# A change to a kernel

A Trainium2 kernel in raw Bass. Each change is traced through the code before it is run; then its result is given, and at the end why.

## The inputs

From the reference program:

~~~python
kernel_name = 'mk_decoder_preln_d1_seqx_r4_25f238'
~~~

The reference program's inputs, by name, type and shape:

~~~text
x: float32 [16, 128, 512]
ctx_2048: float32 [16, 128, 512]
mask_BxS2_bk0: bool [16, 128]
L0_attn_Wq: float32 [512, 512]
L0_attn_bq: float32 [512]
L0_attn_Wk: float32 [512, 512]
L0_attn_bk: float32 [512]
L0_attn_Wv: float32 [512, 512]
L0_attn_bv: float32 [512]
L0_attn_Wo: float32 [512, 512]
L0_attn_bo: float32 [512]
L0_attn_alibi_slopes: float32 [16]
L0_ffn_gate_w: float32 [512, 1536]
L0_ffn_up_w: float32 [512, 1536]
L0_ffn_down_w: float32 [1536, 512]
L0_ffn_gate_scale: float32 [1536]
L0_ffn_up_scale: float32 [1536]
L0_ffn_down_scale: float32 [512]
~~~

## The kernel

This version passes the check below. Parts that the changes do not touch are left out, as marked.

~~~python
from contextlib import ExitStack
import concourse.bass as bass
from concourse import mybir
B, S, D, H, F = 16, 128, 512, 16, 1536
HD = D // H
P = 128
KT = D // P
GT = 4
G = B // GT
TG = GT * S
HG = H // 4
FT = F // P
EPS = 1e-5
CAP = 30.0
X_SCALE = float(D) ** -0.5
NEG = 1e30
UNBOUNDED = 3e38
EXPONENT_BITS = 0x7F800000
MIN_NORMAL = 2.0 ** -6
ROUNDER = 1.5 * 2.0 ** 20
OVERFLOWS = 2.0 ** 128 / 464.0
ALU = mybir.AluOpType
ACT = mybir.ActivationFunctionType
AX = mybir.AxisListType
F32 = mybir.dt.float32
F32R = mybir.dt.float32r
U32 = mybir.dt.uint32
I32 = mybir.dt.int32
U8 = mybir.dt.uint8
Q_BANK, K_BANK, S_BANK, C_BANK, E_BANK = 0, 1, 2, 6, 7
T2_BANK, RO_BANK, XS_BANK, PT_BANK = 2, 3, 4, 5
F_BANK = 5
Q_BUFS = 6
SLABS = 3 * FT
GU_SLABS = 2 * FT
PLACES = (4, 5, 10, 11, 0, 1, 6, 7, 2, 3, 8, 9)
DOWN_FIRST = 8
ROUNDED = ((0, 2, 1, 2), (4, 4, 0, 2)) + ((4, 3, 0, 2),) * (G - 2)
FLAGGED = ((0, 0, 1, 1), (4, 5, 0, 2)) + ((3, 5, 0, 2),) * (G - 2)
PREPARED = ((2, 1, 1, 2), (4, 4, 0, 2)) + ((4, 3, 0, 2),) * (G - 2)
FIRST, REST, ALL = slice(0, P), slice(P, D), slice(0, D)
W_PARTS = ((0, FIRST), (1, FIRST), (0, REST), (1, REST), (2, ALL), (3, ALL))
V_PART, WO_PART = 4, 5
def slabs_at(table, g, hg):
    first = sum(map(sum, table[:g])) + sum(table[g][:hg])
    return range(first, first + table[g][hg])
def slabs_after(table):
    return range(sum(map(sum, table)), SLABS)
def build(nc, x, memT, mem, mask, wT, small, bo, gate_w, up_w, down_w, down_s, out):
    quantized = nc.dram_tensor("quantized", [SLABS, P, 512], F32).ap()
    with ExitStack() as ctx:
        def sb(name, shape, dt, where=ctx):
            return where.enter_context(nc.sbuf_tensor(name, shape, dt))
        def sem(name):
            return ctx.enter_context(nc.semaphore(name))
        bank = [ctx.enter_context(nc.psum_tensor(f"bank{n}", [P, 512], F32)) for n in range(8)]
        x_res = sb("x_res", [P, B, D], F32)
        xn2 = sb("xn2", [P, GT, D], F32)
        identity = sb("identity", [P, P], F32)
        bn = [sb(f"bn{n}", [P, GT, 6], F32) for n in range(2)]
        mv = [sb(f"mv{n}", [P, GT, 2], F32) for n in range(2)]
        var_eps = [sb(f"var_eps{n}", [P, GT], F32) for n in range(2)]
        rstd = [sb(f"rstd{n}", [P, GT], F32) for n in range(2)]
        minus_half = sb("minus_half", [P, GT], F32)
        shift = sb("shift", [P, GT], F32)
        bv_hi = sb("bv_hi", [P, KT], F32R)
        bv_lo = sb("bv_lo", [P, KT], F32R)
        small_c = sb("small_c", [P, 4 * HG + 2 * FT], F32)
        bq_c, bk_c, bv_c, slope_p = (small_c[:, n * HG:(n + 1) * HG] for n in range(4))
        gate_c, up_c = (small_c[:, 4 * HG + n * FT:4 * HG + (n + 1) * FT] for n in range(2))
        half_gate = sb("half_gate", [P, FT], F32)
        fuse_c = sb("fuse_c", [P, FT], F32)
        ones = sb("ones", [P, P], F32)
        sums_to = sb("sums_to", [P, GT, HD], F32)
        rec = sb("rec", [P, S], F32)
        flags = sb("flags", [P, GU_SLABS], F32)
        flag = sb("flag", [P, 1], F32)
        valid = sb("valid", [P, GT], F32)
        x_bias = sb("x_bias", [P, 2], F32)
        x_den = sb("x_den", [P, 2], F32)
        x_rec = sb("x_rec", [P, 2], F32)
        x_w = sb("x_w", [P, 2], F32)
        part_i = sb("part_i", [P, 1], I32)
        bits_i = sb("bits_i", [P, 2], I32)
        odd = sb("odd", [P, 2], F32)
        even = sb("even", [P, 2], F32)
        minus_odd = sb("minus_odd", [P, 1], F32)
        slope_lo = sb("slope_lo", [P, HG], F32)
        slope_part = sb("slope_part", [P, HG], F32)
        in_left = sb("in_left", [P, HG], F32)
        in_right = sb("in_right", [P, HG], F32)
        slope_hi = sb("slope_hi", [P, HG], F32R)
        place_n = sb("place_n", [P, S], F32)
        R_WO, R_XT, R_CT, R_END = 12288, 16384, 20480, 24576
        reduced = sb("reduced", [P, R_END], F32R)
        w_hi = reduced[:, 0:6144].rearrange("p (m k n) -> p m k n", m=3, k=KT)
        w_lo = reduced[:, 6144:12288].rearrange("p (m k n) -> p m k n", m=3, k=KT)
        wo_hi = reduced[:, R_WO:R_WO + 2048].rearrange("p (k n) -> p k n", k=KT)
        wo_lo = reduced[:, R_WO + 2048:R_XT].rearrange("p (k n) -> p k n", k=KT)
        xT_hi = reduced[:, R_XT:R_XT + 2048].rearrange("p (k n) -> p k n", k=KT)
        xT_lo = reduced[:, R_XT + 2048:R_CT].rearrange("p (k n) -> p k n", k=KT)
# ... lines 102 to 107 left out
        with att:
# ... lines 109 to 116 left out
            ctxT = sb("ctxT", [P, TG], F32, att)
            q_w = sb("q_w", [P, Q_BUFS, 512], F32, att)
            q_m = sb("q_m", [P, 2, 512], F32, att)
            q_j = sb("q_j", [P, 2, 512], F32, att)
# ... lines 121 to 139 left out
        x_group_loaded = [sem(f"x_group_loaded{g}") for g in range(G)]
        raw_loaded = [sem(f"raw_loaded{n}") for n in range(len(W_PARTS))]
        small_loaded, bo_loaded, mask_loaded = sem("small_loaded"), sem("bo_loaded"), sem("mask_loaded")
        first_rstd = sem("first_rstd")
# ... lines 144 to 161 left out
        xs_ready, xs_exped, xs_weight = sem("xs_ready"), sem("xs_exped"), sem("xs_weight")
        q_loaded = [sem(f"q_loaded{n}") for n in range(Q_BUFS)]
        q_stored = [sem(f"q_stored{n}") for n in range(Q_BUFS)]
        q_step, q_prepared, q_sum, q_rounded = sem("q_step"), sem("q_prepared"), sem("q_sum"), sem("q_rounded")
        q_over, q_flag, q_flagged, flag_summed = sem("q_over"), sem("q_flag"), sem("q_flagged"), sem("flag_summed")
# ... lines 167 to 174 left out
        def wait_filled(e, item):
            b, n = seat[item]
            e.wait_ge(filled[b], n + 1)
            return bank[b]
        def wait_drained(e, item):
            b, n = seat[item]
            e.wait_ge(drained[b], n + 1)
        def drain_sem(item):
            return drained[seat[item][0]]
        def token_tile(g, i):
            return x_res[:, g * GT + i, :]
        def wait_rounded(e, n):
            if n < GU_SLABS:
                e.wait_ge(q_rounded, n + 1)
            else:
                e.wait_ge(q_flagged, n - GU_SLABS + 1)
        def stored(n):
            return q_stored[n % Q_BUFS], 16 * (n // Q_BUFS + 1)
        def lane_two(g):
            return G - 1 + g
        block = ctx.enter_context(nc.Block())
        @block.tensor
        def _(pe):
            def take(item, b):
                seat[item] = (b, seated[b])
                if seated[b]:
                    pe.wait_ge(drained[b], seated[b])
                seated[b] += 1
                return bank[b], filled[b]
            def transposes(dst, src):
                for k in range(KT):
                    ins = pe.transpose(dst[:, k * S:(k + 1) * S], src[:, k * P:(k + 1) * P], identity[:])
                return ins
            def products(dst, pairs):
                for n, (stationary, moving) in enumerate(pairs):
                    ins = pe.matmul(dst, stationary, moving, start=(n == 0), stop=(n == len(pairs) - 1))
                return ins
            def turn_x(g, i, b):
                dst, done = take(("N", g, i), b)
                pe.wait_ge(xn_ready[0], g * GT + i + 1)
                transposes(dst, xn1[:, i, :]).then_inc(done, 1)
            def v_proj(g, i, b):
                wait_drained(pe, ("N", g, i))
                if g == 0:
                    pe.wait_ge(w_lo_made, V_PART + 1)
                dst, done = take(("V", g, i), b)
                t = slice(i * S, (i + 1) * S)
                products(dst[:], [p for k in range(KT) for p in (
                    (xT_hi[:, k, t], w_hi[:, 2, k]), (xT_hi[:, k, t], w_lo[:, 2, k]),
                    (xT_lo[:, k, t], w_hi[:, 2, k]))]).then_inc(done, 1)
            def wo_proj(g, i, b):
                pe.wait_ge(ctx_lo, (g + 1) * HG)
                if g == 0:
                    pe.wait_ge(w_lo_made, WO_PART + 1)
                dst, done = take(("WO", g, i), b)
                t = slice(i * S, (i + 1) * S)
# ... lines 231 to 259 left out
            def scores(g, hg):
                dst = [take(("S", g, hg, j), S_BANK + j) for j in range(4)]
                if g == 0 and hg == 0:
                    pe.wait_ge(bias_made, 2 * HG)
                for j in range(4):
# ... lines 265 to 299 left out
            def cross(g, k, readout=RO_BANK):
                if 0 <= k - 3 < GT:
                    i = k - 3
                    dst, done = take(("RO", g, i), readout)
                    wait_drained(pe, ("PT", g, i))
                    pe.wait_ge(mem_loaded[i], 16 * (g + 1))
                    pe.matmul(dst[:], x_pT[:, i % 2, :], mem_sb[:, i, :], start=True, stop=True).then_inc(done, 1)
                if 0 <= k - 2 < GT:
                    i = k - 2
                    dst, done = take(("PT", g, i), PT_BANK)
                    pe.wait_ge(xs_exped, g * GT + i + 1)
                    pe.transpose(dst[:, 0:S], x_sc[:, i % 2, :], identity[:]).then_inc(done, 1)
                if 0 <= k - 1 < GT:
                    i = k - 1
                    dst, done = take(("XS", g, i), XS_BANK)
                    wait_drained(pe, ("T2", g, i))
                    pe.wait_ge(memT_loaded[i], 16 * (g + 1))
                    products(dst[:, 0:S], [(x2T[:, k_, :], memT_sb[:, i, k_, :]) for k_ in range(KT)]).then_inc(done, 1)
                if k < GT:
                    dst, done = take(("T2", g, k), T2_BANK)
                    pe.wait_ge(xn_ready[1], g * GT + k + 1)
                    transposes(dst, xn2[:, k, :]).then_inc(done, 1)
            def gate_up(g, f, banks):
                if f == 0:
                    for i in range(GT):
                        wait_drained(pe, ("N", G, i) if g == 0 else ("T3", g, i))
                if g == 0:
                    pe.wait_ge(gu_loaded[f], 16)
                for w, name in ((0, "G"), (1, "U")):
                    dst, done = take((name, g, f), banks[w])
                    products(dst[:], [(gu_w[:, PLACES[f], w, k], part[:, k]) for k in range(KT) for part in x3[g]])\
                        .then_inc(done, 1)
            def turn_x3(g, i, b):
                dst, done = take(("T3", g, i), b)
                pe.wait_ge(xn_ready[1], lane_two(g) * GT + i + 1)
                transposes(dst, xn2[:, i, :]).then_inc(done, 1)
            def down(g, i, b, first=0, last=FT):
                if first == 0:
                    take(("D", g, i), b)
                dst, done = bank[b], filled[b]
                t = slice(i * S, (i + 1) * S)
                for f in range(first, last):
                    if i == 0:
                        pe.wait_ge(f_lo_ready, g * FT + f + 1)
                    if g == 0 and i == 0 and f in (0, DOWN_FIRST):
                        pe.wait_ge(down_loaded if f == 0 else down_late_loaded, 16)
                    for n, part in enumerate((f_hi, f_lo)):
                        ins = pe.matmul(dst[:], part[:, f, t], down_q[:, f], start=(f + n == 0), stop=(f + n == FT))
                if last == FT:
                    ins.then_inc(done, 1)
            def bias_through():
                pe.wait_ge(bv_split, 2)
                pe.wait_ge(w_lo_made, WO_PART + 1)
                dst, done = take(("BO",), PT_BANK)
                products(dst[:], [(part[:, k:k + 1].to_broadcast([P, P]), w[:, k]) for k in range(KT)
                                  for part, w in ((bv_hi, wo_hi), (bv_hi, wo_lo), (bv_lo, wo_hi))]).then_inc(done, 1)
            def flag_sum():
                dst, done = take(("F",), F_BANK)
                pe.wait_ge(flag_summed, 1)
                pe.matmul(dst[:, 0:1], ones[:], flag[:], start=True, stop=True).then_inc(done, 1)
            pe.wait_ge(identity_made, 1)
            for i in range(GT):
                turn_x(0, i, S_BANK + i)
            first_qk("Q")
            first_qk("K")
            for g in range(G):
                scores(g, 0)
                qk_proj("Q", g, 1)
                if g >= 2:
                    cross(g - 2, 2)
                qk_proj("K", g, 1)
                if g >= 2:
                    cross(g - 2, 3)
                for i in range(GT):
                    v_proj(g, i, (C_BANK, E_BANK, Q_BANK, K_BANK)[i])
                    if g == 0 and i == 1:
                        bias_through()
                    if g >= 2 and i != 2:
                        cross(g - 2, (4, 5, None, 6)[i], RO_BANK if i < 3 else Q_BANK)
                context(g, 0)
                scores(g, 1)
                qk_proj("Q", g, 2)
                qk_proj("K", g, 2)
                if g:
                    for i in range(GT):
                        wo_proj(g - 1, i, (C_BANK, E_BANK, Q_BANK, K_BANK)[i])
                context(g, 1)
                scores(g, 2)
                qk_proj("Q", g, 3)
                qk_proj("K", g, 3)
                for i in range(GT):
                    turn_x(g + 1, i, (S_BANK, S_BANK + 1, K_BANK, Q_BANK)[i])
                if g == G - 1:
                    flag_sum()
                context(g, 2)
                scores(g, 3)
                if g < G - 1:
                    qk_proj("Q", g + 1, 0)
                    if g:
                        cross(g - 1, 0)
                    qk_proj("K", g + 1, 0)
                    if g:
                        cross(g - 1, 1)
                    context(g, 3)
            gate_up(0, 0, (0, 1))
            cross(G - 2, 0)
            gate_up(0, 1, (PT_BANK, RO_BANK))
            context(G - 1, 3)
            cross(G - 2, 1)
            for f in range(2, FT):
                pair = ((0, 1), (6, 7))[f % 2]
                gate_up(0, f, pair[::-1] if 4 <= f < 8 else pair)
                if f < 7:
                    cross(G - 2, f)
                else:
                    cross(G - 1, f - 7)
                if 3 <= f < 7:
                    wo_proj(G - 1, f - 3, (6, 0)[f % 2])
            for g in range(G):
                if g:
                    for f in range(FT):
                        gate_up(g, f, (2 * f % 8, (2 * f + 1) % 8))
                if g < G - 1:
                    for i in range(GT):
                        turn_x3(g + 1, i, (2, 0, 1, 5)[i] if g == 0 else i)
                if g == 0:
                    down(0, 0, 6, 0, DOWN_FIRST)
                    cross(G - 1, 5)
                    down(0, 1, 7, 0, DOWN_FIRST)
                    cross(G - 1, 6)
                    down(0, 0, 6, DOWN_FIRST)
                    down(0, 1, 7, DOWN_FIRST)
                    down(0, 2, 2)
                    down(0, 3, 4)
                else:
                    for i in range(GT):
                        down(g, i, 4 + i)
        @block.sync
        def _(sp):
            x_t = x.rearrange("b s d -> s b d")
            def weights(n):
                m, cols = W_PARTS[n]
                sp.dma_start(raw[m].rearrange("p (k n) -> p k n", k=KT)[:, :, cols],
                             wT[m].rearrange("(k p) n -> p k n", p=P)[:, :, cols]).then_inc(raw_loaded[n], 16)
            for i in range(GT):
                sp.dma_start(x_res[:, i, :], x_t[:, i, :]).then_inc(x_first_loaded[i], 16)
            sp.dma_start(small_c[:], small).then_inc(small_loaded, 16)
            weights(0)
            weights(1)
            weights(2)
            weights(3)
            weights(V_PART)
            sp.dma_start(bo_b[:], bo.partition_broadcast(P)).then_inc(bo_loaded, 16)
            weights(WO_PART)
            sp.dma_start(mask_u8[:].rearrange("p b s -> p (b s)"), mask.partition_broadcast(P)).then_inc(mask_loaded, 16)
            def load_slab(n):
                if n >= SLABS:
                    return
                dst = q_w[:, n % Q_BUFS, :]
                if n >= Q_BUFS:
                    sp.wait_ge(*stored(n - Q_BUFS))
                    sp.wait_ge(q_over, n - Q_BUFS + 1)
                if n < GU_SLABS:
                    src = (gate_w, up_w)[n % 2].rearrange("(k p) (f m) -> f p k m", p=P, m=P)[n // 2]
                    sp.dma_start(dst.rearrange("p (k m) -> p k m", k=KT), src).then_inc(q_loaded[n % Q_BUFS], 16)
                else:
                    src = down_w.rearrange("(f p) n -> f p n", p=P)[n - GU_SLABS]
                    sp.dma_start(dst, src).then_inc(q_loaded[n % Q_BUFS], 16)
            def store_slab(n):
                wait_rounded(sp, n)
                sp.dma_start(quantized[n], q_w[:, n % Q_BUFS, :]).then_inc(q_stored[n % Q_BUFS], 16)
            def load_memT(g, i):
                if g:
                    wait_filled(sp, ("XS", g - 1, i))
                else:
                    sp.wait_ge(w_lo_made, WO_PART + 1)
                sp.dma_start(memT_sb[:, i], memT[g * GT + i].rearrange("(k p) m -> p k m", p=P)).then_inc(memT_loaded[i], 16)
            def load_mem(g, i):
                if g:
                    wait_filled(sp, ("RO", g - 1, i))
                sp.dma_start(mem_sb[:, i, :], mem[g * GT + i]).then_inc(mem_loaded[i], 16)
            def load_gate_up(f):
                for n in (2 * f, 2 * f + 1):
                    sp.wait_ge(*stored(n))
                sp.dma_start(gu_w[:, PLACES[f]].rearrange("p w k n -> p w (k n)").bitcast(F32),
                             quantized[2 * f:2 * f + 2].rearrange("w p n -> p w n")).then_inc(gu_loaded[f], 16)
            for m in range(G - 1):
                sp.wait_ge(w_lo_made, m + 3)
                sp.dma_start(x_res[:, GT * (m + 1):GT * (m + 2), :], x_t[:, GT * (m + 1):GT * (m + 2), :])\
                    .then_inc(x_group_loaded[m + 1], 16)
            for n in range(Q_BUFS):
                load_slab(n)
            def slab_steps(slabs):
                for n in slabs:
                    store_slab(n)
                    load_slab(n + Q_BUFS)
            for g in range(G):
                for hg in range(HG):
                    slabs = slabs_at(ROUNDED, g, hg)
                    if hg == 0 and g == G - 1:
                        slab_steps(slabs[:2])
                        slabs = slabs[2:]
                        wait_filled(sp, ("V", g, GT - 1))
                        for f in range(4):
                            load_gate_up(f)
                    if hg == (0 if g == G - 1 else 1) and g:
                        for i in range(GT):
                            load_memT(g - 1, i)
                        for i in range(GT):
                            load_mem(g - 1, i)
                    if g == G - 1 and hg == 3:
                        wait_filled(sp, ("K", g, HG - 1))
                        for f in range(4, FT):
                            load_gate_up(f)
                    slab_steps(slabs)
            slab_steps(slabs_after(ROUNDED))
            for i in range(GT):
                load_memT(G - 1, i)
            for i in range(GT):
                load_mem(G - 1, i)
            for n in range(SLABS - Q_BUFS, SLABS):
                sp.wait_ge(*stored(n))
            wait_filled(sp, ("WO", G - 1, GT - 1))
            sp.dma_start(down_q[:, 0:DOWN_FIRST].bitcast(F32),
                         quantized[GU_SLABS:GU_SLABS + DOWN_FIRST].rearrange("f p n -> p f n")).then_inc(down_loaded, 16)
            wait_filled(sp, ("XS", G - 1, GT - 1))
            sp.dma_start(down_c[:], down_s.partition_broadcast(P)).then_inc(down_c_loaded, 16)
            wait_filled(sp, ("U", 0, FT - 1))
            sp.dma_start(down_q[:, DOWN_FIRST:].bitcast(F32),
                         quantized[GU_SLABS + DOWN_FIRST:].rearrange("f p n -> p f n")).then_inc(down_late_loaded, 16)
            for t in range(B):
                sp.wait_ge(y_ready, t + 1)
                sp.dma_start(out[t], y_sb[:, t % 2, :]).then_inc(y_stored[t % 2], 16)
            sp.wait_ge(y_stored[0], 16 * B // 2)
            sp.wait_ge(y_stored[1], 16 * B // 2)
        @block.gpsimd
        def _(pool):
            pool.memset(identity[:], 0.0).then_inc(consts_made, 1)
            pool.memset(ones[:], 1.0).then_inc(consts_made, 1)
            pool.memset(minus_half[:], -0.5).then_inc(consts_made, 1)
            pool.memset(sums_to[:], 0.0).then_inc(consts_made, 1)
            pool.iota(part_i[:], pattern=[[0, 1]], base=0, channel_multiplier=1).then_inc(part_made, 1)
            pool.iota(place_n[:], pattern=[[1, S]], base=0, channel_multiplier=0,
                      allow_small_or_imprecise_dtypes=True).then_inc(place_made, 1)
            pool.wait_ge(consts_made, 4)
            pool.affine_select(out=identity[:], in_=identity[:], compare_op=ALU.not_equal, fill=1.0,
                               base=0, pattern=[[-1, P]], channel_multiplier=1).then_inc(identity_made, 1)
            for i in range(GT):
                pool.memset(sums_to[:, i, i * HD // GT:(i + 1) * HD // GT], 1.0).then_inc(sums_to_made, 1)
            def norm_scale(lane, n):
                added = n + (1 if lane else GT)
                pool.wait_ge(var_ready[lane], n * GT + GT)
                pool.tensor_scalar(var_eps[lane][:], mv[lane][:, :, 1], EPS, 1.0, ALU.add, ALU.mult)\
                    .then_inc(eps_added[lane], 1)
                pool.wait_ge(eps_added[lane], added)
                pool.tensor_tensor(rstd[lane][:], var_eps[lane][:], minus_half[:], ALU.pow).then_inc(rstd_ready[lane], 1)
            def low_part(g, hg):
                m = g * HG + hg
                pool.wait_ge(ctx_hi, m + 1)
                pool.tensor_tensor(cT_lo[:, hg, :], ctxT[:], cT_hi[:, hg, :].bitcast(F32), ALU.subtract)\
                    .then_inc(ctx_lo, 1)
            def causal(g, hg):
                for j in range(4):
                    pool.wait_ge(exped, (g * HG + hg) * 4 + j + 1)
                    pool.affine_select(out=probs[:, j], in_=probs[:, j], compare_op=ALU.is_ge, fill=0.0,
                                       base=0, pattern=[[0, GT], [1, S]], channel_multiplier=-1).then_inc(masked, 1)
            def round_slabs(slabs):
                for n in slabs:
                    w, m = q_w[:, n % Q_BUFS, :], q_m[:, n % 2, :]
                    pool.wait_ge(q_prepared, n + 1)
                    pool.tensor_tensor(w, w, m, ALU.add).then_inc(q_sum, 1)
                    pool.wait_ge(q_sum, n + 1)
                    pool.tensor_tensor(w, w, m, ALU.subtract).then_inc(q_rounded, 1)
            def flag_slabs(slabs):
                for n in slabs:
                    if n >= GU_SLABS:
                        w = q_w[:, n % Q_BUFS, :]
                        pool.wait_ge(q_flag, n + 1)
                        pool.tensor_tensor(w, w, q_j[:, n % 2, :], ALU.add).then_inc(q_flagged, 1)
            def add_bo(g, i):
                pool.wait_ge(xn_ready[0], (g + 1) * GT)
                if g == 0:
                    wait_drained(pool, ("BO",))
                pool.tensor_tensor(token_tile(g, i), token_tile(g, i), bo_b[:], ALU.add).then_inc(bo_added, 1)
            pool.wait_ge(bits_cast, 1)
            pool.tensor_scalar(even[:], odd[:], -1.0, 1.0, ALU.mult, ALU.add).then_inc(slope_step, 1)
            pool.tensor_scalar(minus_odd[:], odd[:, 0:1], -1.0, 1.0, ALU.mult, ALU.mult).then_inc(slope_step, 1)
            for i in range(GT):
                pool.wait_ge(eps_added[0], i + 1)
                pool.tensor_tensor(rstd[0][:, i:i + 1], var_eps[0][:, i:i + 1], minus_half[:, i:i + 1], ALU.pow)\
                    .then_inc(first_rstd, 1)
            pool.wait_ge(small_loaded, 16)
            pool.tensor_scalar(slope_hi[:], slope_p[:], 1.0, 1.0, ALU.mult, ALU.mult).then_inc(slope_step, 1)
            pool.wait_ge(slope_step, 3)
            pool.tensor_tensor(slope_lo[:], slope_p[:], slope_hi[:].bitcast(F32), ALU.subtract).then_inc(slope_step, 1)
            pool.tensor_scalar(slope_part[:], slope_hi[:].bitcast(F32), even[:, 1:2], 1.0, ALU.mult, ALU.mult)\
                .then_inc(slope_step, 1)
            pool.wait_ge(slope_step, 5)
            pool.tensor_scalar(slope_lo[:], slope_lo[:], odd[:, 1:2], 1.0, ALU.mult, ALU.mult).then_inc(slope_step, 1)
            pool.wait_ge(slope_step, 6)
            pool.tensor_tensor(slope_part[:], slope_part[:], slope_lo[:], ALU.add).then_inc(slope_step, 1)
            pool.wait_ge(slope_step, 7)
            pool.tensor_scalar(in_left[:], slope_part[:], odd[:, 0:1], 1.0, ALU.mult, ALU.mult).then_inc(slope_step, 1)
            pool.tensor_scalar(in_right[:], slope_part[:], even[:, 0:1], 1.0, ALU.mult, ALU.mult).then_inc(slope_step, 1)
            for g in range(G):
                slabs = slabs_at(ROUNDED, g, 0)
                if g:
                    round_slabs(slabs[:1])
                causal(g, 0)
                if g:
                    low_part(g - 1, 3)
                    norm_scale(0, g + 1)
                    for i in range(2):
                        add_bo(g, i)
                    round_slabs(slabs[1:])
                else:
                    for i in range(GT):
                        add_bo(g, i)
                    round_slabs(slabs)
                flag_slabs(slabs_at(FLAGGED, g, 0))
                slabs = slabs_at(ROUNDED, g, 1)
                if g:
                    round_slabs(slabs[:1])
                else:
                    norm_scale(0, g + 1)
                causal(g, 1)
                if g == 0:
                    low_part(g, 0)
                    round_slabs(slabs)
                else:
                    for i in range(2, GT):
                        add_bo(g, i)
                    round_slabs(slabs[1:])
                flag_slabs(slabs_at(FLAGGED, g, 1))
                if g:
                    low_part(g, 0)
                if g:
                    norm_scale(1, g - 1)
                slabs = slabs_at(ROUNDED, g, 2)
                if g:
                    round_slabs(slabs[:1])
                causal(g, 2)
                low_part(g, 1)
                round_slabs(slabs[1:] if g else slabs)
                flag_slabs(slabs_at(FLAGGED, g, 2))
                slabs = slabs_at(ROUNDED, g, 3)
                if g:
                    round_slabs(slabs[:1])
                causal(g, 3)
                low_part(g, 2)
                round_slabs(slabs[1:] if g else slabs)
                flag_slabs(slabs_at(FLAGGED, g, 3))
            def ffn_low(g, f):
                pool.wait_ge(f_hi_ready, g * FT + f + 1)
                pool.tensor_tensor(f_lo[:, f, :], fused[:, f % 2, :], f_hi[:, f, :].bitcast(F32),
                                   ALU.subtract).then_inc(f_lo_ready, 1)
            late, flagged = slabs_after(ROUNDED), slabs_after(FLAGGED)
            ffn_low(0, 0)
            low_part(G - 1, 3)
            ffn_low(0, 1)
            round_slabs(late[:1])
            for f in range(2, FT):
                ffn_low(0, f)
                round_slabs(late[f - 1:f])
                flag_slabs(flagged[f - 2:f - 1])
                if f == 6:
                    norm_scale(1, G - 1)
                if f == 9:
                    norm_scale(1, lane_two(1))
            for g in range(1, G):
                for f in range(FT):
                    ffn_low(g, f)
                    if f == 6 and g < G - 1:
                        norm_scale(1, lane_two(g + 1))
        @block.scalar
        def _(act):
            def weight_high(n):
                m, cols = W_PARTS[n]
                act.wait_ge(raw_loaded[n], 16)
                dst = w_hi[:, m] if m < 3 else wo_hi
                act.activation(dst[:, :, cols], raw[m].rearrange("p (k n) -> p k n", k=KT)[:, :, cols],
                               ACT.Copy).then_inc(w_hi_made, 1)
            def x_high(g, i):
                src = wait_filled(act, ("N", g, i))
                act.activation(xT_hi[:, :, i * S:(i + 1) * S], src[:].rearrange("p (k s) -> p k s", k=KT),
                               ACT.Copy).then_inc(xT_hi_ready, 1)
            def k_out(g, hg):
                src = wait_filled(act, ("K", g, hg))
                act.activation(kT[:], src[:], ACT.Identity, bias=bk_c[:, hg:hg + 1]).then_inc(drain_sem(("K", g, hg)), 1)
            def q_out(g, hg):
                src = wait_filled(act, ("Q", g, hg))
                act.activation(qT[:], src[:], ACT.Identity, bias=bq_c[:, hg:hg + 1]).then_inc(drain_sem(("Q", g, hg)), 1)
            def v_out(g, i):
                src = wait_filled(act, ("V", g, i))
                act.activation(v[:, i, :], src[:], ACT.Copy).then_inc(drain_sem(("V", g, i)), 1)
            def norm_apply(g):
                act.wait_ge(shift_made, 2 + g - 1)
                for i in range(GT):
                    act.activation(xn1[:, i, :], token_tile(g % G, i), ACT.Identity, bias=shift[:, i:i + 1],
                                   scale=rstd[0][:, i:i + 1]).then_inc(xn_ready[0], 1)
            def tanh(g, hg, j):
                src = wait_filled(act, ("S", g, hg, j))
                act.activation(probs[:, j].rearrange("p i s -> p (i s)"), src[:], ACT.Tanh,
                               scale=1.0 / (float(HD) ** 0.5 * CAP)).then_inc(drain_sem(("S", g, hg, j)), 1)
            def exp(g, hg, j):
                wait_drained(act, ("S", g, hg, j))
                act.activation(probs[:, j], probs[:, j], ACT.Exp, scale=CAP).then_inc(exped, 1)
            def context_high(g, hg):
                if g and hg == 0:
                    wait_filled(act, ("WO", g - 1, GT - 1))
                wait_drained(act, ("C", g, hg))
                act.activation(cT_hi[:, hg, :], ctxT[:], ACT.Copy).then_inc(ctx_hi, 1)
            def flag_slabs(slabs):
                for n in slabs:
                    w, over = q_w[:, n % Q_BUFS, :], q_j[:, n % 2, :]
                    act.wait_ge(q_rounded, n + 1)
                    if n - 2 >= GU_SLABS:
                        act.wait_ge(q_flagged, n - 2 - GU_SLABS + 1)
                    act.activation(over, w, ACT.Copy, scale=OVERFLOWS).then_inc(q_over, 1)
                    act.wait_ge(q_over, n + 1)
                    act.activation(over, over, ACT.Copy, scale=0.0,
                                   accum_out=flags[:, n:n + 1] if n < GU_SLABS else None).then_inc(q_flag, 1)
            def cross(g, k):
                if 0 <= k - 2 < GT:
                    i = k - 2
                    src = wait_filled(act, ("PT", g, i))
                    act.activation(x_pT[:, i % 2, :], src[:, 0:S], ACT.Copy).then_inc(drain_sem(("PT", g, i)), 1)
                if 0 <= k - 1 < GT:
                    n = (k - 1) % 2
                    act.wait_ge(xs_ready, g * GT + k)
                    act.activation(x_sc[:, n, :], x_sc[:, n, :], ACT.Exp, bias=x_bias[:, n:n + 1],
                                   accum_out=x_den[:, n:n + 1]).then_inc(xs_exped, 1)
                if k < GT:
                    src = wait_filled(act, ("T2", g, k))
                    act.activation(x2T[:].rearrange("p k s -> p (k s)"), src[:], ACT.Copy)\
                        .then_inc(drain_sem(("T2", g, k)), 1)
            def norm_first(i):
                act.wait_ge(shift_made, i + 1)
                act.activation(xn1[:, i, :], token_tile(0, i), ACT.Identity, bias=shift[:, i:i + 1],
                               scale=rstd[0][:, i:i + 1]).then_inc(xn_ready[0], 1)
# ... lines 740 to 751 left out
            k_out(0, 0)
            weight_high(V_PART)
            for g in range(G):
                flagged = slabs_at(FLAGGED, g, 0)
                for j in range(4):
                    tanh(g, 0, j)
# ... lines 758 to 769 left out
                else:
                    weight_high(WO_PART)
                for i in range(GT):
                    if i < 3:
                        v_out(g, i)
                        if g >= 2 and i < 2:
                            cross(g - 2, 4 + i)
                        flag_slabs(flagged[i:i + 1 if i < 2 else None])
# ... lines 778 to 787 left out
                else:
                    norm_apply(g + 1)
                flag_slabs(slabs_at(FLAGGED, g, 1))
                if g:
                    context_high(g, 0)
# ... lines 793 to 799 left out
                for i in range(GT):
                    x_high(g + 1, i)
                flag_slabs(slabs_at(FLAGGED, g, 2))
                if g < G - 1:
                    for j in range(4):
# ... lines 805 to 813 left out
                    context_high(g, 2)
                    flag_slabs(slabs_at(FLAGGED, g, 3))
            def x3_high(g):
                for i in range(GT):
                    src = wait_filled(act, ("T3", g, i))
                    act.activation(cT_hi[:, :, i * S:(i + 1) * S], src[:].rearrange("p (k s) -> p k s", k=KT),
                                   ACT.Copy).then_inc(x3_hi_ready, 1)
            def gate(g, f):
                src = wait_filled(act, ("G", g, f))
                act.activation(tanh_g[:, f % 2, :], src[:], ACT.Tanh, scale=half_gate[:, f:f + 1]).then_inc(tanh_ready, 1)
            def high(g, f):
                wait_drained(act, ("U", g, f))
                if g == 0 and f == 1:
                    act.wait_ge(bo_added, B)
                if g == 0 and f == 2:
                    wait_filled(act, ("C", G - 1, HG - 1))
                if g == 0 and f == 6:
                    act.wait_ge(ctx_lo, G * HG)
                    for n in range(SLABS - Q_BUFS, SLABS):
                        act.wait_ge(*stored(n))
                if g == 0 and f == FT - 1:
                    wait_filled(act, ("XS", G - 1, GT - 1))
                act.activation(f_hi[:, f, :], fused[:, f % 2, :], ACT.Copy).then_inc(f_hi_ready, 1)
            late = slabs_after(FLAGGED)
            act.wait_ge(fuse_c_made, 3)
            for j in range(4):
# ... lines 840 to 848 left out
            gate(0, 1)
            flag_slabs(slabs_at(FLAGGED, G - 1, 3))
            high(0, 1)
            cross(G - 2, 1)
# ... lines 853 to 873 left out
        def _(dve):
            def norm_stats(lane, n, i, tile):
                dve.bn_stats(bn[lane][:, i, :], tile).then_inc(bn_done[lane], 1)
            def norm_moments(lane, n):
                for i in range(GT):
                    dve.wait_ge(bn_done[lane], n * GT + i + 1)
                    dve.bn_aggr(mv[lane][:, i, :], bn[lane][:, i, :]).then_inc(var_ready[lane], 1)
            def norm_apply(lane, n, g):
                dst = (xn1, xn2)[lane]
                dve.wait_ge(rstd_ready[lane], n + lane)
                for i in range(GT):
                    dve.tensor_scalar(dst[:, i, :], token_tile(g, i), mv[lane][:, i, 0:1], rstd[lane][:, i:i + 1],
                                      ALU.subtract, ALU.mult).then_inc(xn_ready[lane], 1)
            def x_low(g, i):
                dve.wait_ge(xT_hi_ready, g * GT + i + 1)
                b, _ = seat["N", g, i]
                dve.tensor_tensor(xT_lo[:, :, i * S:(i + 1) * S], bank[b][:].rearrange("p (k s) -> p k s", k=KT),
                                  xT_hi[:, :, i * S:(i + 1) * S].bitcast(F32), ALU.subtract)\
                    .then_inc(drain_sem(("N", g, i)), 1)
            def bias_out():
                src = wait_filled(dve, ("BO",))
                dve.wait_ge(bo_loaded, 16)
                dve.tensor_tensor(bo_b[:], src[:], bo_b[:], ALU.add).then_inc(drain_sem(("BO",)), 1)
            def norm_shift(g):
                dve.wait_ge(rstd_ready[0], g)
                dve.tensor_scalar(shift[:], mv[0][:, :, 0], -1.0, None, ALU.mult).then_inc(shift_step, 1)
                dve.wait_ge(shift_step, g - 1)
                dve.tensor_tensor(shift[:], shift[:], rstd[0][:], ALU.mult).then_inc(shift_made, 1)
            def wo_out(g, i):
                src = wait_filled(dve, ("WO", g, i))
                t = token_tile(g, i)
                dve.wait_ge(bo_added, g * GT + i + 1)
                dve.tensor_tensor(t, src[:], t, ALU.add).then_inc(drain_sem(("WO", g, i)), 1)
                wait_drained(dve, ("WO", g, i))
                norm_stats(1, g, i, t)
            def normalize_context(g, hg):
                m = g * HG + hg
                sums = wait_filled(dve, ("E", g, hg))
                dve.reciprocal(rec[:], sums[:, 0:S]).then_inc(drain_sem(("E", g, hg)), 1)
                wait_drained(dve, ("E", g, hg))
                if m:
                    dve.wait_ge(ctx_lo, m)
                for i in range(GT):
                    dve.stream_shuffle(ctxT[:, i * S:(i + 1) * S], rec[:], [i * HD // GT] * HD).then_inc(spread, 1)
                dve.wait_ge(spread, (m + 1) * GT)
                src = wait_filled(dve, ("C", g, hg))
                dve.tensor_tensor(ctxT[:], src[:], ctxT[:], ALU.mult).then_inc(drain_sem(("C", g, hg)), 1)
            def masks(g):
                if g == 0:
                    dve.wait_ge(mask_loaded, 16)
                dve.tensor_copy(mask_cap[:], mask_u8[:, g * GT:(g + 1) * GT, :]).then_inc(mask_step, 1)
                dve.wait_ge(mask_step, g + 1)
                dve.tensor_reduce(valid[:], mask_cap[:], AX.X, ALU.max).then_inc(mask_ready, 1)
                dve.wait_ge(mask_ready, 2 * g + 1)
                dve.tensor_scalar(mask_cap[:], mask_cap[:], UNBOUNDED, -NEG, ALU.mult, ALU.add).then_inc(mask_ready, 1)
            def cross(g, k):
                if 0 <= k - 3 < GT:
                    i = k - 3
                    n = i % 2
                    at = g * GT + i
                    dve.wait_ge(xs_exped, at + 1)
                    dve.reciprocal(x_rec[:, n:n + 1], x_den[:, n:n + 1]).then_inc(xs_weight, 1)
                    dve.wait_ge(xs_weight, 2 * at + 1)
                    dve.tensor_tensor(x_w[:, n:n + 1], x_rec[:, n:n + 1], valid[:, i:i + 1], ALU.mult).then_inc(xs_weight, 1)
                    dve.wait_ge(xs_weight, 2 * at + 2)
                    src = wait_filled(dve, ("RO", g, i))
                    t = token_tile(g, i)
                    dve.scalar_tensor_tensor(t, src[:], x_w[:, n:n + 1], t, ALU.mult, ALU.add)\
                        .then_inc(drain_sem(("RO", g, i)), 1)
                if 0 <= k - 1 < GT:
                    i = k - 1
                    n = i % 2
                    src = wait_filled(dve, ("XS", g, i))
                    dve.wait_ge(mask_ready, 2 * g + 2)
                    dve.scalar_tensor_tensor(x_sc[:, n, :], src[:, 0:S], X_SCALE, mask_cap[:, i, :], ALU.mult,
                                             ALU.min).then_inc(drain_sem(("XS", g, i)), 1)
                    wait_drained(dve, ("XS", g, i))
                    dve.tensor_reduce(x_bias[:, n:n + 1], x_sc[:, n, :], AX.X, ALU.max, negate=True)\
                        .then_inc(xs_ready, 1)
            def prepare_slabs(slabs):
                for n in slabs:
                    w, m = q_w[:, n % Q_BUFS, :], q_m[:, n % 2, :]
                    dve.wait_ge(q_loaded[n % Q_BUFS], 16 * (n // Q_BUFS + 1))
                    if n > 1:
                        dve.wait_ge(q_rounded, n - 1)
                    dve.tensor_scalar(m.bitcast(U32), w.bitcast(U32), EXPONENT_BITS, None, ALU.bitwise_and).then_inc(q_step, 1)
                    dve.wait_ge(q_step, n + 1)
                    dve.tensor_scalar(m, m, MIN_NORMAL, ROUNDER, ALU.max, ALU.mult).then_inc(q_prepared, 1)
            def weight_low(n):
                m, cols = W_PARTS[n]
                dve.wait_ge(w_hi_made, n + 1)
                hi, lo = (w_hi[:, m], w_lo[:, m]) if m < 3 else (wo_hi, wo_lo)
                dve.tensor_tensor(lo[:, :, cols], raw[m].rearrange("p (k n) -> p k n", k=KT)[:, :, cols],
                                  hi[:, :, cols].bitcast(F32), ALU.subtract).then_inc(w_lo_made, 1)
            dve.wait_ge(part_made, 1)
            dve.tensor_scalar(bits_i[:, 0:1], part_i[:], 1, None, ALU.bitwise_and).then_inc(bits_made, 1)
            dve.tensor_scalar(bits_i[:, 1:2], part_i[:], 2, 1, ALU.bitwise_and, ALU.logical_shift_right).then_inc(bits_made, 1)
            dve.wait_ge(bits_made, 2)
            dve.tensor_copy(odd[:], bits_i[:]).then_inc(bits_cast, 1)
            def first_shift(i):
                dve.wait_ge(first_rstd, i + 1)
                dve.tensor_scalar(shift[:, i:i + 1], mv[0][:, i, 0:1], rstd[0][:, i:i + 1], -1.0, ALU.mult, ALU.mult)\
                    .then_inc(shift_made, 1)
            for i in range(GT):
                dve.wait_ge(x_first_loaded[i], 16)
                norm_stats(0, 0, i, token_tile(0, i))
                dve.wait_ge(bn_done[0], i + 1)
                dve.bn_aggr(mv[0][:, i, :], bn[0][:, i, :]).then_inc(var_ready[0], 1)
                dve.wait_ge(var_ready[0], i + 1)
                dve.tensor_scalar(var_eps[0][:, i:i + 1], mv[0][:, i, 1:2], EPS, None, ALU.add).then_inc(eps_added[0], 1)
                if 1 <= i < 3:
                    first_shift(i - 1)
            dve.wait_ge(xn_ready[0], 2)
            for i in range(2, GT):
                dve.wait_ge(first_rstd, i + 1)
                dve.tensor_scalar(xn1[:, i, :], token_tile(0, i), mv[0][:, i, 0:1], rstd[0][:, i:i + 1],
                                  ALU.subtract, ALU.mult).then_inc(xn_ready[0], 1)
            x_low(0, 0)
            x_low(0, 1)
            weight_low(0)
            x_low(0, 2)
            x_low(0, 3)
            weight_low(1)
            dve.wait_ge(slope_step, 9)
            dve.wait_ge(place_made, 1)
            for hg in range(HG):
                dve.tensor_scalar(bias_l[:, hg, :], place_n[:], even[:, 0:1], in_left[:, hg:hg + 1], ALU.mult, ALU.add)\
                    .then_inc(bias_made, 1)
                dve.tensor_scalar(bias_r[:, hg, :], place_n[:], minus_odd[:], in_right[:, hg:hg + 1], ALU.mult, ALU.add)\
                    .then_inc(bias_made, 1)
            for n in range(2, len(W_PARTS)):
                weight_low(n)
            dve.wait_ge(small_loaded, 16)
            dve.tensor_scalar(half_gate[:], gate_c[:], 0.5, None, ALU.mult).then_inc(fuse_c_made, 1)
            dve.tensor_tensor(fuse_c[:], gate_c[:], up_c[:], ALU.mult).then_inc(fuse_c_made, 1)
            dve.tensor_copy(bv_hi[:], bv_c[:]).then_inc(bv_split, 1)
            dve.wait_ge(bv_split, 1)
            dve.tensor_tensor(bv_lo[:], bv_c[:], bv_hi[:].bitcast(F32), ALU.subtract).then_inc(bv_split, 1)
            dve.wait_ge(fuse_c_made, 2)
            dve.tensor_scalar(fuse_c[:], fuse_c[:], 0.5, None, ALU.mult).then_inc(fuse_c_made, 1)
            def next_stats(g):
                if g < G:
                    dve.wait_ge(x_group_loaded[g], 16)
                for i in range(GT):
                    norm_stats(0, g, i, token_tile(g % G, i))
                norm_moments(0, g)
            for g in range(G):
                if g:
                    normalize_context(g - 1, 3)
                slabs = slabs_at(PREPARED, g, 0)
                if g >= 2:
                    cross(g - 2, 2)
                    prepare_slabs(slabs[:1])
                    cross(g - 2, 3)
                    prepare_slabs(slabs[1:2])
                    cross(g - 2, 4)
                    prepare_slabs(slabs[2:3])
                    cross(g - 2, 5)
                    prepare_slabs(slabs[3:])
                    cross(g - 2, 6)
                else:
                    if g == 0:
                        next_stats(1)
                        bias_out()
                    prepare_slabs(slabs)
                if g:
                    masks(g - 1)
                normalize_context(g, 0)
                slabs = slabs_at(PREPARED, g, 1)
                if g == 0:
                    norm_apply(0, 1, 1)
                else:
                    norm_shift(g + 1)
                prepare_slabs(slabs[:1])
                if g:
                    wo_out(g - 1, 0)
                    prepare_slabs(slabs[1:2])
                    wo_out(g - 1, 1)
                    prepare_slabs(slabs[2:])
                    wo_out(g - 1, 2)
                    wo_out(g - 1, 3)
                    norm_moments(1, g - 1)
                if g == G - 1:
                    dve.wait_ge(q_flag, GU_SLABS)
                    dve.tensor_reduce(flag[:], flags[:], AX.X, ALU.add).then_inc(flag_summed, 1)
                normalize_context(g, 1)
                if g:
                    norm_apply(1, g - 1, g - 1)
                prepare_slabs(slabs_at(PREPARED, g, 2))
                if g == G - 1:
                    src = wait_filled(dve, ("F",))
                    dve.tensor_tensor(fuse_c[:], fuse_c[:], src[:, 0:1].to_broadcast([P, FT]), ALU.add)\
                        .then_inc(drain_sem(("F",)), 1)
                    wait_drained(dve, ("F",))
                for i in range(GT):
                    x_low(g + 1, i)
                normalize_context(g, 2)
                slabs = slabs_at(PREPARED, g, 3)
                prepare_slabs(slabs[:1])
                if g < G - 1:
                    next_stats(g + 2)
                    if g:
                        cross(g - 1, 1)
                prepare_slabs(slabs[1:])
            def x3_low(g):
                for i in range(GT):
                    b, _ = seat["T3", g, i]
                    dve.wait_ge(x3_hi_ready, (g - 1) * GT + i + 1)
                    dve.tensor_tensor(cT_lo[:, :, i * S:(i + 1) * S], bank[b][:].rearrange("p (k s) -> p k s", k=KT),
                                      cT_hi[:, :, i * S:(i + 1) * S].bitcast(F32), ALU.subtract)\
                        .then_inc(drain_sem(("T3", g, i)), 1)
            def fuse(g, f):
                at = g * FT + f
                gates, _ = seat["G", g, f]
                dve.wait_ge(tanh_ready, at + 1)
                dve.scalar_tensor_tensor(silu2[:, f % 2, :], tanh_g[:, f % 2, :], 1.0, bank[gates][:], ALU.add, ALU.mult)\
                    .then_inc(drain_sem(("G", g, f)), 1)
                wait_drained(dve, ("G", g, f))
                ups = wait_filled(dve, ("U", g, f))
                if at >= 2:
                    dve.wait_ge(f_lo_ready, at - 1)
                dve.scalar_tensor_tensor(fused[:, f % 2, :], ups[:], fuse_c[:, f:f + 1], silu2[:, f % 2, :],
                                         ALU.mult, ALU.mult).then_inc(drain_sem(("U", g, f)), 1)
            def y_out(g):
                for i in range(GT):
                    src = wait_filled(dve, ("D", g, i))
                    t = g * GT + i
                    if t == 0:
                        dve.wait_ge(down_c_loaded, 16)
                    if t >= 2:
                        dve.wait_ge(y_stored[t % 2], 16 * (t // 2))
                    dve.tensor_tensor(y_sb[:, t % 2, :], src[:], down_c[:], ALU.mult).then_inc(drain_sem(("D", g, i)), 1)
                    wait_drained(dve, ("D", g, i))
                    dve.tensor_tensor(y_sb[:, t % 2, :], y_sb[:, t % 2, :], token_tile(g, i), ALU.add).then_inc(y_ready, 1)
            late = slabs_after(PREPARED)
            fuse(0, 0)
            fuse(0, 1)
            normalize_context(G - 1, 3)
            cross(G - 2, 1)
            for f in range(2, FT):
# ... lines 1114 to 1118 left out
                if 3 <= f < 7:
                    wo_out(G - 1, f - 3)
                prepare_slabs(late[f - 2:f - 1])
                if f == 6:
                    norm_moments(1, G - 1)
# ... lines 1124 to 1151 left out
def kernel(**inputs):
# ... lines 1153 to 1156 left out
    def per_partition(vector):
        return np.ascontiguousarray(vector.reshape(-1, P).T)
# ... lines 1159 to 1174 left out
    args = [nc.dram_tensor(k, v.shape, mybir.dt.from_np(v.dtype), kind="ExternalInput").ap()
            for k, v in arrays.items()]
    out = nc.dram_tensor("out", (B, S, D), F32, kind="ExternalOutput").ap()
# ... lines 1178 to 1181 left out
~~~

## The check

Each version is built for the chip and then run in the instruction-level simulator with its race detector on. The run must end, and the outputs must be finite and agree with the reference within bounds. A version can fail by a data race, a semaphore race, a deadlock, NaN or inf, wrong values, a read of memory that it has not written, or a refusal by the build. The simulator fills memory that was never written with NaN and refuses most reads of bytes that still belong to an earlier tile. The race detector takes semaphore waits and drains, with what follows from them, as order. Queue order serves between TensorE's matmuls and transposes, except in the row-tile case below; on another engine it does not order a compute instruction's write after an earlier compute instruction's read, whatever the distance. It also counts as data races, when nothing orders them, two engines on one PSUM bank and 32-partition quadrant, reads included; two matmuls from different row tiles of one tiling mode into one bank and quadrant; and two Pool instructions in which different Q7 cores both read or both write the same 16 partitions, the cores being counted from each operand's start partition. A wait on an engine's compute instruction covers its earlier compute instructions. Most reads of SBUF or PSUM bytes last written under another tensor's name are refused, padding included.

## Change 1, to the kernel above

~~~diff
--- before.py
+++ after.py
@@ -35,9 +35,9 @@
 GU_SLABS = 2 * FT
 PLACES = (4, 5, 10, 11, 0, 1, 6, 7, 2, 3, 8, 9)
 DOWN_FIRST = 8
-ROUNDED = ((0, 2, 1, 2), (4, 4, 0, 2)) + ((4, 3, 0, 2),) * (G - 2)
-FLAGGED = ((0, 0, 1, 1), (4, 5, 0, 2)) + ((3, 5, 0, 2),) * (G - 2)
-PREPARED = ((2, 1, 1, 2), (4, 4, 0, 2)) + ((4, 3, 0, 2),) * (G - 2)
+ROUNDED = ((4, 1, 1, 2), (4, 4, 0, 2), (3, 3, 0, 2), (2, 3, 0, 2))
+FLAGGED = ((3, 1, 1, 2), (4, 5, 0, 2), (2, 4, 0, 2), (3, 3, 0, 1))
+PREPARED = ((4, 2, 1, 2), (4, 4, 0, 2), (3, 3, 0, 2), (2, 3, 0, 2))
 FIRST, REST, ALL = slice(0, P), slice(P, D), slice(0, D)
 W_PARTS = ((0, FIRST), (1, FIRST), (0, REST), (1, REST), (2, ALL), (3, ALL))
 V_PART, WO_PART = 4, 5
@@ -372,7 +372,7 @@
                     cross(g - 2, 3)
                 for i in range(GT):
                     v_proj(g, i, (C_BANK, E_BANK, Q_BANK, K_BANK)[i])
-                    if g == 0 and i == 1:
+                    if g == 0 and i == 2:
                         bias_through()
                     if g >= 2 and i != 2:
                         cross(g - 2, (4, 5, None, 6)[i], RO_BANK if i < 3 else Q_BANK)
@@ -483,12 +483,12 @@
                     sp.wait_ge(*stored(n))
                 sp.dma_start(gu_w[:, PLACES[f]].rearrange("p w k n -> p w (k n)").bitcast(F32),
                              quantized[2 * f:2 * f + 2].rearrange("w p n -> p w n")).then_inc(gu_loaded[f], 16)
+            for n in range(Q_BUFS):
+                load_slab(n)
             for m in range(G - 1):
                 sp.wait_ge(w_lo_made, m + 3)
                 sp.dma_start(x_res[:, GT * (m + 1):GT * (m + 2), :], x_t[:, GT * (m + 1):GT * (m + 2), :])\
                     .then_inc(x_group_loaded[m + 1], 16)
-            for n in range(Q_BUFS):
-                load_slab(n)
             def slab_steps(slabs):
                 for n in slabs:
                     store_slab(n)
@@ -613,9 +613,9 @@
                         add_bo(g, i)
                     round_slabs(slabs[1:])
                 else:
+                    round_slabs(slabs)
                     for i in range(GT):
                         add_bo(g, i)
-                    round_slabs(slabs)
                 flag_slabs(slabs_at(FLAGGED, g, 0))
                 slabs = slabs_at(ROUNDED, g, 1)
                 if g:
@@ -1001,7 +1001,7 @@
                     .then_inc(bias_made, 1)
                 dve.tensor_scalar(bias_r[:, hg, :], place_n[:], minus_odd[:], in_right[:, hg:hg + 1], ALU.mult, ALU.add)\
                     .then_inc(bias_made, 1)
-            for n in range(2, len(W_PARTS)):
+            for n in range(2, V_PART + 1):
                 weight_low(n)
             dve.wait_ge(small_loaded, 16)
             dve.tensor_scalar(half_gate[:], gate_c[:], 0.5, None, ALU.mult).then_inc(fuse_c_made, 1)
@@ -1032,20 +1032,23 @@
                     prepare_slabs(slabs[3:])
                     cross(g - 2, 6)
                 else:
+                    prepare_slabs(slabs[:2])
+                    if g == 0:
+                        weight_low(WO_PART)
+                    prepare_slabs(slabs[2:])
                     if g == 0:
                         next_stats(1)
                         bias_out()
-                    prepare_slabs(slabs)
                 if g:
                     masks(g - 1)
                 normalize_context(g, 0)
                 slabs = slabs_at(PREPARED, g, 1)
                 if g == 0:
                     norm_apply(0, 1, 1)
+                    prepare_slabs(slabs)
                 else:
                     norm_shift(g + 1)
-                prepare_slabs(slabs[:1])
-                if g:
+                    prepare_slabs(slabs[:1])
                     wo_out(g - 1, 0)
                     prepare_slabs(slabs[1:2])
                     wo_out(g - 1, 1)
~~~

### Trace

1. The hunks in diff order.
 - Tables: `ROUNDED`, `FLAGGED` and `PREPARED` are rewritten. They drive the loops over `q_w`, `q_m`, `q_j` and semaphores `q_prepared`, `q_sum`, `q_rounded`, `q_over`, `q_flag`, `q_flagged`, `q_stored`.
 - PE: `bias_through()` moves from after `v_proj(0, 1)` to after `v_proj(0, 2)`; bank 5 (`PT_BANK`), `w_lo_made`, `bv_split`.
 - Sync: the six first `load_slab` calls move ahead of the three `x_res` group loads.
 - Pool: at g = 0, `round_slabs(slabs)` comes before the four `add_bo(0, i)`.
 - DVE prologue: the `weight_low` loop stops at `V_PART` (n = 2..4).
 - DVE main loop: for g < 2, two slabs are prepared, then `weight_low(WO_PART)` at g = 0, then the rest, then `next_stats(1)` and `bias_out`; at hg = 1 with g = 0 all slabs are prepared after `norm_apply(0, 1, 1)`.

2. Table totals. New `ROUNDED` rows sum to 8, 10, 8, 7 = 33; old ones to 5, 10, 9, 9 = 33. New `FLAGGED`: 7, 11, 8, 7 = 33; old 2, 11, 10, 10 = 33. New `PREPARED`: 9, 10, 8, 7 = 34; old 6, 10, 9, 9 = 34. `SLABS` is 36, so the late tails are still 33..35, 33..35 and 34..35, and the late slices keep their lengths.

3. Cumulative counts at the end of each (g, hg), new tables.
 - Prepared: 4 6 7 9 | 13 17 17 19 | 22 25 25 27 | 29 32 32 34.
 - Rounded: 4 5 6 8 | 12 16 16 18 | 21 24 24 26 | 28 31 31 33.
 - Flagged: 3 4 5 7 | 11 16 16 18 | 20 24 24 26 | 29 32 32 33.
 In the old tables, flagged ran 16 21 21 23 at g = 2 and 26 31 31 33 at g = 3, against rounded 19 22 22 24 and 28 31 31 33. Flagged never passed rounded there. In the new tables it passes at (3, 0), 29 against 28, and at (3, 1), 32 against 31. Step 8 takes that up.

4. PE `bias_through` later. Could bank 5 be seated differently? Its occupant before is ("S", 0, 0, 3) and the next is scores(0, 1); `v_proj` 2 and 3 use banks 0 and 1. The seat order on bank 5 is unchanged. It waits `w_lo_made` 6, which DVE now raises in g = 0 after preparing slabs 0 and 1. Apart from DVE's own `q_step`, `prepare_slabs` for n = 0 and 1 waits only `q_loaded`, since `if n > 1` guards the `q_rounded` wait. `weight_low(5)` waits `w_hi_made` 6 from ACT's `weight_high(WO_PART)`, issued before the v_out loop. DVE then reaches `bias_out`, which waits BO filled. No cycle is seen here; the bodies of `scores` and `qk_proj` are partly left out.

5. Sync order. The first six loads have `n >= Q_BUFS` false, so no wait precedes them, and `q_w` is fresh memory under its own name. The x groups still wait `w_lo_made` 3, 4, 5, all raised by the DVE prologue (n = 0..4). `load_memT(0, i)` still waits `WO_PART + 1` = 6, which remains the last increment. The declarations of `raw` are left out; the printed waits stay matched to the same parts.

6. Slabs at g = 0. Pool runs `causal(0, 0)`, then rounds 0..3. DVE prepares 2 after `q_rounded` 1 and 3 after `q_rounded` 2. ACT flags 0, 1, 2 after v_out 0, 1, 2, needing `q_rounded` 1, 2, 3. Pool then does `add_bo(0, i)`, waiting `xn_ready[0]` 4 and BO drained by `bias_out`, which DVE reaches once slab 3 is prepared. `norm_scale(0, 1)` waits `var_ready[0]` 8 from `next_stats(1)`, earlier in DVE. At hg = 1, DVE prepares 4 and 5; slab 5 needs `q_rounded` 4. The exps of (0, 0) lie in lines left out, so their place before the flags is not shown. Nothing printed closes a loop.

7. Middle trip, (1, 0). DVE prepares 9..12; slab 12 needs `q_rounded` 11 and load 12, which needs `q_over` 7, the last of g = 0's seven flags. Pool rounds 8 before causal and 9..11 after `low_part(0, 3)`, `norm_scale(0, 2)` and two `add_bo`. ACT flags 7..10, needing at most `q_rounded` 11; rounded reaches 12 in this same stage, so supply covers the demand. Pool's own `flag_slabs` is empty here, since it acts only under `if n >= GU_SLABS`, with `GU_SLABS` = 24.

8. Last group, (3, 0). Does Pool wait on a flag for a slab it has not rounded?
 - `slabs_at(ROUNDED, 3, 0)` is range(26, 28). Pool runs `round_slabs(slabs[:1])` (26), causal, low_part, norm_scale, add_bo, `round_slabs(slabs[1:])` (27). `q_rounded` is then 28.
 - Next in Pool's queue is `flag_slabs(slabs_at(FLAGGED, g, 0))`, range(26, 29). For n = 28, which is ≥ 24, it executes `pool.wait_ge(q_flag, n + 1)`, that is 29.
 - `q_flag` rises only in ACT's `flag_slabs`, once per slab in order; its 29th increment belongs to slab 28. Before it ACT does `act.wait_ge(q_rounded, n + 1)`, also 29.
 - `q_rounded` rises only in Pool's `round_slabs`. Slab 28 is the first of `slabs_at(ROUNDED, 3, 1)` = range(28, 31), behind the stuck wait in the same queue.
 Could some other increment fill the gap? The counts are exact, one per slab, and Pool is the sole source of `q_rounded`. The Trainium skill's overview says each engine has its own instruction stream and they meet only through semaphores, so nothing lets Pool pass the wait. Pool waits for ACT, and ACT waits for Pool.

9. Remaining places. (3, 1) would repeat the pattern: flagged range(29, 32) includes slab 31, rounded only at (3, 3). The sync branch at g = 3, `slab_steps(slabs[:2])`, now takes both slabs 26 and 27 and leaves none, harmlessly; `store_slab(26)` needs `q_flagged` 3, which Pool supplies before slab 28. DVE's `wait_ge(q_flag, GU_SLABS)` needs 24, reached by (2, 1). These change nothing about step 8.

10. Weighing. The reorderings of weights, loads and bias hold on the printed lines. The table mismatch stops Pool and ACT on every schedule, at slab 28 in the last group, before any output is produced. The forecast is a hang: Pool at `q_flag` ≥ 29 and ACT at `q_rounded` ≥ 29.

Verdict before the run: it deadlocks (chance of passing: 3 in 100).

### Result

The version deadlocked.

~~~text
DeadlockException: Deadlock detected!
simulate(): machine quiescent with 50 timeline(s) still parked — deadlock:
  core 0 I-1951: parked on SemWait { wait: SyncWait { sync_type: semaphore, id: 149, ant_name: Some("drained1"), wait_mode: sem_ge_imm, wait_value: Some(23), wait_reg: None }, receive_overhead_ns: 29 }
  core 0 I-4148: parked on SemWait { wait: SyncWait { sync_type: semaphore, id: 197, ant_name: Some("q_flagged"), wait_mode: sem_ge_imm, wait_value: Some(5), wait_reg: None }, receive_overhead_ns: 0 }
  core 0 I-4600: parked on SemWait { wait: SyncWait { sync_type: semaphore, id: 196, ant_name: Some("q_flag"), wait_mode: sem_ge_imm, wait_value: Some(29), wait_reg: None }, receive_overhead_ns: 35 }
[cut]
~~~

## Trying a fix

Step 8 found it: `q_flag` 29 is Pool's wait for slab 28; `q_flagged` 5 is sync's `store_slab(28)`. `drained1` 23 is a bank-1 wait; the list is cut before ACT's line. The last `FLAGGED` row must stay within `ROUNDED` at (3, 0) and (3, 1), keeping sum 7.

~~~diff
--- before.py
+++ after.py
@@ -37,5 +37,5 @@
 DOWN_FIRST = 8
 ROUNDED = ((4, 1, 1, 2), (4, 4, 0, 2), (3, 3, 0, 2), (2, 3, 0, 2))
-FLAGGED = ((3, 1, 1, 2), (4, 5, 0, 2), (2, 4, 0, 2), (3, 3, 0, 1))
+FLAGGED = ((3, 1, 1, 2), (4, 5, 0, 2), (2, 4, 0, 2), (2, 3, 0, 2))
 PREPARED = ((4, 2, 1, 2), (4, 4, 0, 2), (3, 3, 0, 2), (2, 3, 0, 2))
 FIRST, REST, ALL = slice(0, P), slice(P, D), slice(0, D)
~~~

Flagged in the last group becomes 28 31 31 33, equal to rounded, so Pool rounds every slab before waiting for its flag. The sum stays 33 and the late tail is unchanged. ACT's flag of slab 30 still needs `q_flagged` 5, which Pool supplies after rounding without needing that flag. Loads 32 and 33 need `q_over` 27 and 28, both raised at (3, 0). The remaining risk is a race or wait in left-out lines that the hang hid. Chance of passing: 88 in 100.

The patched version passed the check.

The run confirms that the one-row patch cures the fault; the patched version was not run on a chip. Pool now rounds each slab of the last group before it waits for its flag, and no wait was removed. The patch gives up only the earlier flagging: slab 28 moves from (3, 0) to (3, 1) and slab 31 from (3, 1) to (3, 3). The change's other hunks stand, though no run tested one alone.

## Why change 1 failed

The rule comes from the code: Pool both rounds slabs and, for `n >= GU_SLABS`, waits in the same queue for their flags. So the running flagged count must not exceed the rounded count at any stage that flags such a slab. The original tables kept to this throughout.

A chip would hang too (not run): the Trainium skill's page on debugging hangs lists an unsatisfiable set of semaphore waits as a usual cause.

The trace in hindsight. The trace's forecast of a hang was right, and step 8 decided it. Step 9's second place, slab 31 at (3, 1), recounts correctly, and the same row mends it: the patched version has flagged 31 against rounded 31 there. Steps 4, 5 and 6 rested partly on left-out lines (`scores`, `qk_proj`, the `raw` declarations, the place of the exps). The patched version keeps those reorderings and passed, which settles these doubts for the simulator.

To carry over. When per-stage work tables for a two-engine exchange are retuned, compare their running totals at every stage, not just the row sums: an engine must not wait for a reply about an item it produces only later in its own queue.
